# A change to a kernel

A Trainium2 kernel in raw Bass. Each change is traced through the code before it is run; then its result is given, and at the end why.

## The inputs

From the reference program:

~~~python
kernel_name = 'mk_gps_d2_gnn_r8_6b84e8'
~~~

The reference program's inputs, by name, type and shape:

~~~text
x: float32 [1250, 768]
src: int32 [20000]
dst: int32 [20000]
L0_gnn_W: float32 [64, 64]
L0_gnn_attn_l: float32 [1, 12, 64]
L0_gnn_attn_r: float32 [1, 12, 64]
L0_gnn_W_res: float32 [64, 64]
L0_mix_w_qkv: float32 [768, 2304]
L0_mix_w_proj: float32 [768, 768]
L0_mix_b_proj: float32 [768]
L0_ffn_router_w: float32 [8, 768]
L0_ffn_router_b: float32 [8]
L0_ffn_expert_w: float32 [8, 768, 768]
L0_ffn_expert_b: float32 [8, 768]
L1_gnn_W1: float32 [768, 768]
L1_gnn_b1: float32 [768]
L1_gnn_W2: float32 [768, 768]
L1_gnn_b2: float32 [768]
L1_mix_w_qkv: float32 [768, 2304]
L1_mix_w_proj: float32 [768, 768]
L1_mix_b_proj: float32 [768]
L1_ffn_Wg: float32 [8, 768]
L1_ffn_bg: float32 [8]
L1_ffn_W1: float32 [8, 768, 384]
L1_ffn_b1: float32 [8, 384]
L1_ffn_W2: float32 [8, 384, 768]
L1_ffn_b2: float32 [8, 768]
~~~

## The kernel

This version passes the check below. Parts that the changes do not touch are left out, as marked.

~~~python
import concourse.bass as bass
from concourse import mybir
F32 = mybir.dt.float32
FR = mybir.dt.float32r
BF16 = mybir.dt.bfloat16
F16 = mybir.dt.float16
I32 = mybir.dt.int32
U32 = mybir.dt.uint32
ALU = mybir.AluOpType
ACT = mybir.ActivationFunctionType
AX = mybir.AxisListType
P = 128
N = 1250
NT, T = 10, 125
C = 768
KC = C // P
E = 20000
ET = E // T
H, D = 12, 64
NP = H // 2
DW = D + 1
AR = 44
NE = 8
FH = 384
KT = NT * 2
ET_MAX = (2 * N + NE * (P - 1)) // P
ET_MAX += ET_MAX % 2
# ... lines 28 to 34 stand in the diff
LN_EPS = 1e-5
SLOPE = 0.2
TINY = 1e-37
# ... lines 38 to 45 stand in the diff
class Jobs:
    def __init__(self):
        self.owner, self.at = [], {}
    def add(self, name, owners):
        self.at[name] = len(self.owner)
        self.owner += owners
    def filled(self, m):
        return sum(o is not None for o in self.owner[:m + 1])
    def emptied(self, who, m):
        return sum(o == who for o in self.owner[:m + 1])
def plan_jobs():
# ... lines 57 to 81 left out
            j.add(f"proj0_{t - 1}", [v] * 2)
# ... lines 83 to 90 stand in the diff
            for c in range(len(QC)):
                j.add(f"lnt2_{2 * c}", [a] * 2)
                j.add(f"lnt2_{2 * c + 1}", [a] * 2)
# ... lines 94 to 106 stand in the diff
    J = plan_jobs()
    cursor = [(nc.sbuf_base + 63) // 32 * 32]
    def sb(name, shape, dt=F32):
        n = 1
        for s in shape[1:]:
            n *= s
        n *= 2 if dt in (BF16, F16) else 4
        t = nc.alloc_sbuf_tensor_at(name, shape, dt, offset=cursor[0])
        cursor[0] += (n + 31) // 32 * 32
        return t[:]
    PS = nc.alloc_psum_tensor("PS", [P, 8, 512], F32)[:]
    X = sb("X", [T, NT, C])
    xt_base = cursor[0]
    XT = sb("XT", [P, KC, N])
    at_base = cursor[0]
    AT = sb("AT", [T, NT, N], FR)
    ident = sb("ident", [P, P])
    ones = sb("ones", [P, P])
    onesr = sb("onesr", [P, P], FR)
    stats = sb("stats", [T, NT, 12])
    mv = sb("mv", [T, NT, 2])
    std = sb("std", [T, NT])
    rstd = sb("rstd", [T, NT])
# ... lines 130 to 136 left out
    io128 = sb("io128", [T, P], BF16)
# ... lines 138 to 143 stand in the diff
    XN = sb("XN", [T, XNB, C])
    cursor[0] = top - XNB * C * 4
    ARW = sb("ARW", [AR, N])
    cursor[0] = top - XNB * C * 4
# ... lines 148 to 152 left out
    cursor[0] = top - XNB * C * 4 - 8192
# ... lines 154 to 164 left out
    cursor[0] = base
# ... lines 166 to 171 left out
    cursor[0] = small
    QT = sb("QT", [P, KC, N])
    cursor[0] = at_base
    KR = sb("KR", [T, NT, C])
    TQ = sb("TQ", [P, 2, 2, 418])
    BB = sb("BB", [T, C])
# ... lines 178 to 180 left out
    cursor[0] = base
    RBS1 = sb("RB_1", [T, 2, DMAX])
    cursor[0] = base
# ... lines 184 to 194 left out
    cursor[0] = top - XNB * C * 4 - 8192 - 3904
# ... lines 196 to 207 left out
    cursor[0] = base + 5024
    WR = sb("WR", [T, WSLOTS, 2, DMAX])
    RBS += [RBS1, sb("RB_2", [T, 2, DMAX])]
    N1 = sb("N1", [T, 4, P])
# ... lines 212 to 219 stand in the diff
    SELB = sb("SELB", [T, NT + 1, NE])
# ... lines 221 to 238 left out
    cursor[0] = xt_base
# ... lines 240 to 243 left out
    cursor[0] = at_base
# ... lines 245 to 249 left out
    cursor[0] = small
    QK = sb("QK", [P, KC, N])
    K2 = sb("K2", [P, 2, 418])
    JK = sb("JK", [P, 2, 418])
    yg_base = cursor[0]
    YG1 = sb("YG1", [T, YB[1], C])
    assert cursor[0] <= top - XNB * C * 4
    cursor[0] = yg_base
    BB1 = sb("BB1", [T, 2, C])
    assert cursor[0] <= top - XNB * C * 4
    cursor[0] = top - XNB * C * 4 - YB[3] * C * 4
# ... lines 261 to 263 left out
    cursor[0] = gt_base
# ... lines 265 to 268 left out
    assert cursor[0] <= gt_base + NT * 2 * H * 4
# ... lines 270 to 280 stand in the diff
    w_in = [sem("w_in0"), sem("w_in1")]
    consts = sem("consts")
    pe_filled, act_emptied, dve_emptied = sem("pe_filled"), sem("act_emptied"), sem("dve_emptied")
    ln_var, ln_std, xn_ready = sem("ln_var"), sem("ln_std"), sem("xn_ready")
    wide_ready, edge_f, ranged, table_ready = sem("wide_ready"), sem("edge_f"), sem("ranged"), sem("table_ready")
    oh_ready, oh_free, acc_done, arow_ready, tr_filled, tr_emptied = (sem(s) for s in (
        "oh_ready", "oh_free", "acc_done", "arow_ready", "tr_filled", "tr_emptied"))
    vz_ready, gmax_ready, arw_ready, r_exp, r_out, f_ready = (sem(s) for s in (
        "vz_ready", "gmax_ready", "arw_ready", "r_exp", "r_out", "f_ready"))
    wbd_ready, wbd_zero, iota_done = sem("wbd_ready"), sem("wbd_zero"), sem("iota_done")
    w_ready, w_left, acc_full, ut_ready, fin_pe, rdn_ready, n1_ready, fin_dve, pool_step = (sem(s) for s in (
        "w_ready", "w_left", "acc_full", "ut_ready", "fin_pe", "rdn_ready", "n1_ready", "fin_dve", "pool_step"))
    rb_in = [sem(f"rb_in{b}") for b in range(RSLOTS)]
    kexp, qexp, kvb_zero = sem("kexp"), sem("qexp"), sem("kvb_zero")
    gexp_in, gexp_out, gates_ready = sem("gexp_in"), sem("gexp_out"), sem("gates_ready")
    w_used, sum_step = sem("w_used"), sem("sum_step")
# ... lines 297 to 302 stand in the diff
    y_cleared = sem("y_cleared")
    stage_done = sem("stage_done")
    xn_out = [sem(f"xn_out{b}") for b in range(XNB)]
    sel_ready, ranked, tab_ready, y_all = sem("sel_ready"), sem("ranked"), sem("tab_ready"), sem("y_all")
    eb_in, experts_done = sem("eb_in"), sem("experts_done")
    yg_in = {L: [sem(f"yg_in{L}{b}") for b in range(YB[L])] for L in (1, 3)}
    xg_in, turned_n, xgt_ready, y_filled, y_free, ys_out, yg_used, hid_filled, hid_summed, hid_ready, ht_filled, \
        ht_ready = ({L: [sem(f"{n}{L}{b}") for b in range(2)] for L in (1, 3)} for n in (
# ... lines 311 to 318 left out
    def xn_stores(L, b):
        return 32 * (len(range(b, NT, XNB)) * (1 if L == 1 else 2))
# ... lines 321 to 336 left out
    U_EW, U_MIX1, U_GCN, U_FF = 4, 12, 16, 18
# ... lines 338 to 341 left out
    last = lambda name, n: J.at[name] + n - 1
# ... lines 343 to 346 left out
    def _(sp):
        sp.dma_start(EI[:, 0:2, :], src.rearrange("(a p e) -> p a e", a=2, p=80)).then_inc(e_in, 16)
        sp.dma_start(EI[:, 2:4, :], dst.rearrange("(a p e) -> p a e", a=2, p=80)).then_inc(e_in, 16)
        def x_group(g):
            t0, t1 = XGROUPS[g]
            xs = x[t0 * T:t1 * T, :].rearrange("(t p) c -> p t c", p=T)
# ... lines 353 to 369 left out
        def unit_left(u):
            sp.wait_ge(pe_filled, J.filled(used[u]))
# ... lines 372 to 381 left out
        load(1)
# ... lines 383 to 388 stand in the diff
            sp.dma_start(WBD[o:o + D, P + o:P + o + D], gWresT).then_inc(wbd_ready, 16)
# ... lines 390 to 397 left out
        for u, (c, p) in enumerate(UNITS):
# ... lines 399 to 401 left out
            if u >= RSLOTS:
                sp.wait_ge(w_ready, 20 * (u - RSLOTS + 1))
# ... lines 404 to 411 stand in the diff
        expert_loads(1, U_EW, U_MIX1)
        sp.wait_ge(experts_done, 1)
        load(U_MIX1)
        sp.wait_ge(pe_filled, J.filled(J.at["q1_0"]))
        load(U_MIX1 + 1)
        sp.wait_ge(stage_done, 2)
        sp.dma_start(BB1[:, 0, :], b2.partition_broadcast(T)).then_inc(mix_bias, 16)
        sp.dma_start(BB1[:, 1, :], bp1.partition_broadcast(T)).then_inc(mix_bias, 16)
# ... lines 420 to 422 left out
        sp.wait_ge(stage_done, 3)
        sp.dma_start(B1C, b1c).then_inc(misc_in, 16)
        unit_left(U_GCN)
        load(U_GCN + 1)
# ... lines 427 to 434 stand in the diff
        expert_loads(3, U_FF, len(units))
        for t in range(NT):
            sp.wait_ge(yg_used[3], summed(3, 2 * t + 1))
            sp.dma_start(out[t * T:t * T + PA, :], X[0:PA, t, :]).then_inc(stored, 16)
            sp.dma_start(out[t * T + PA:(t + 1) * T, :], X[PA:T, t, :]).then_inc(stored, 16)
        sp.wait_ge(stored, 32 * NT)
    @block.gpsimd
    def _(pool):
        nc.gpsimd.memset(ident, 0.0).then_inc(pool_step, 1)
# ... lines 444 to 451 left out
        nc.gpsimd.iota(gidx_i, pattern=[[T, 2], [T, NT]], base=0, channel_multiplier=0).then_inc(consts, 1)
# ... lines 453 to 458 stand in the diff
            pool.drain()
            nc.gpsimd.tensor_copy(IDX[:, b:b + 1], IDXF[:, b:b + 1])
            pool.drain()
            nc.gpsimd.indirect_dma_start(out=XG[:, b, :], out_offset=None, in_=xn_d,
                                         in_offset=bass.IndirectOffsetOnAxis(ap=IDX[:, b:b + 1], axis=0)
                                         ).then_inc(xg_in[L][b], 16)
        def gathers(L, k):
            ahead = 1 if L == 1 else 2
            pool.wait_ge(tab_ready, k)
            for b in range(XNB):
                pool.wait_ge(xn_out[b], xn_stores(L, b))
# ... lines 470 to 489 left out
    def _(pe):
        def begin(m):
            for k in range(m - 8, -1, -1):
                if k % 8 == m % 8 and J.owner[k]:
                    pe.wait_ge(act_emptied if J.owner[k] == "act" else dve_emptied, J.emptied(J.owner[k], k))
                    break
            return bank(m)
        def transpose_tile(L, t, m):
            pe.wait_ge(xn_ready, L * NT + t + 1)
            for b in range(2):
                ps = begin(m + b)
                for k in range(3):
# ... lines 502 to 513 stand in the diff
        def rows(m0, lhsT, w, t, halves=2, last_inc=None):
            for b in range(halves):
                ps = begin(m0 + b)
                for k in range(KC):
                    last = nc.tensor.matmul(ps[0:T, 0:HC], lhsT[:, k, t * T:(t + 1) * T], w[:, k, b * HC:(b + 1) * HC],
                                            start=(k == 0), stop=(k == KC - 1))
                last.then_inc(pe_filled, 1)
        def columns(m0, w, rhs):
            for q in range(KC):
                for c, (o, n) in enumerate(CH):
# ... lines 524 to 527 left out
                    last.then_inc(pe_filled, 1)
        pe.wait_ge(consts, 1)
        pe.wait_ge(edge_f, 1)
        ps = begin(0)
# ... lines 532 to 535 left out
        ps = begin(J.at["spans"])
# ... lines 537 to 541 left out
        ps = begin(J.at["rng"])
        nc.tensor.transpose(ps[0:1, 0:2 * NT], rng, ident[0:2 * NT, 0:2 * NT]).then_inc(pe_filled, 1)
        pe.wait_ge(gw_in, 48)
        ps = begin(J.at["attn_vec"])
# ... lines 546 to 569 left out
        ps = begin(J.at["att_max"])
# ... lines 571 to 663 left out
        def turned_unit(u):
# ... lines 665 to 667 left out
            if u:
                pe.wait_ge(fin_dve, u)
            for j in range(2):
                for i in range(nt):
                    nc.tensor.transpose(PS[0:T, 4 + j, i * DW:(i + 1) * DW], UT[:, u % 2, j, i * T:(i + 1) * T],
                                        ident[0:DW, 0:DW])
            for i in range(nt):
                t = t0 + i
# ... lines 676 to 681 stand in the diff
                k = u * NT + s
                for j in range(2):
                    if s == 0 and u >= 2:
                        pe.wait_ge(ut_ready, 2 * (u - 2) + j + 1)
                    pe.wait_ge(w_ready, 2 * k + j + 1)
# ... lines 687 to 690 left out
                if s < NT - 1:
# ... lines 692 to 708 stand in the diff
            n = NT * NE
            nc.tensor.matmul(ps[0:T, 0:n], before, SEL.rearrange("p t e -> p (t e)"), start=True, stop=False)
            nc.tensor.matmul(ps[0:T, 0:n], ones[0:T, 0:T], SELB[:, 0:NT, :].rearrange("p t e -> p (t e)"), start=False, stop=True)
            nc.tensor.matmul(ps[0:T, n:n + NE], ones[0:T, 0:T], SELB[:, NT, :], start=True, stop=True).then_inc(pe_filled, 1)
# ... lines 713 to 717 left out
            last.then_inc(pe_filled, 1)
            m = J.at[f"tokens{L}"]
            pe.wait_ge(act_emptied, J.emptied("act", m))
            pe.wait_ge(dve_emptied, J.emptied("dve", m))
# ... lines 722 to 734 left out
        def weights_of(L, n, u0):
            e = nc.tensor.value_load(TAB[0:1, 0, bass.ds(n, 1)], min_val=0, max_val=NE - 1)
            c = copies[u0]
# ... lines 738 to 744 stand in the diff
        def expert0(n, a):
# ... lines 746 to 765 left out
        for c, (o, n) in enumerate(QC):
# ... lines 767 to 769 left out
            pe.wait_ge(act_emptied, J.emptied("act", J.at[f"lnt2_{2 * c + 1}"] + 1))
            for q in range(KC):
                ps = begin(J.at[f"q1_{c}"] + q)
                for k in range(KC):
                    last = nc.tensor.matmul(ps[:, 0:n], w[:, k, q * P:(q + 1) * P], XT[:, k, o:o + n],
                                            start=(k == 0), stop=(k == KC - 1))
# ... lines 776 to 797 stand in the diff
        pe.wait_ge(hf_hi, 20)
        pe.wait_ge(hf_used, 20)
        for q in range(KC):
            for c, (o, n) in enumerate(CH):
# ... lines 802 to 806 left out
                last.then_inc(pe_filled, 1)
        w = weights(U_GCN + 1)
        pe.wait_ge(h1_ready, 18)
# ... lines 810 to 825 stand in the diff
        FC = FH // P
# ... lines 827 to 867 left out
    def _(act):
# ... lines 869 to 886 stand in the diff
        def turned_tile(L, t):
            for b in range(2):
                ps = full(J.at[f"lnt{L}_{t}"] + b)
                nc.scalar.activation(XT[:, 3 * b:3 * b + 3, t * T:(t + 1) * T],
                                     ps[:, 0:3 * T].rearrange("p (k n) -> p k n", k=3), ACT.Copy).then_inc(act_emptied, 1)
# ... lines 892 to 937 left out
        def empty_round(r):
# ... lines 939 to 946 left out
            else:
                w = min(4 * q + 4, NT) - 4 * q
                nc.scalar.activation(AT[:, 4 * q:4 * q + w, g * T:(g + 1) * T],
                                     ps[:, 0:w * T].rearrange("p (s n) -> p s n", s=w), ACT.Copy).then_inc(tr_emptied, 1)
        round_of = {key: r for r, key in enumerate(TRR)}
        act.wait_ge(iota_done, 1)
        nc.scalar.activation(F[:, :, :, D:D + 1], P2.unsqueeze(3), ACT.Copy).then_inc(f_ready, 1)
        for g in range(NT):
# ... lines 955 to 959 left out
            for c, (o, n) in enumerate(CH):
                nc.scalar.activation(AROW[:, g % 2, o:o + n], PS[0:T, 3 * (g % 2) + c, 0:n], ACT.Copy).then_inc(arow_ready, 1)
            if g >= 1:
                for q in range(3):
# ... lines 964 to 969 stand in the diff
                act.wait_ge(acc_full, 2 * u + j + 1)
                if u >= 2 and j == 0:
# ... lines 972 to 977 stand in the diff
            for j in range(2):
                for i in range(nt):
# ... lines 980 to 985 stand in the diff
        def columns_of(L, n, a):
# ... lines 987 to 990 left out
            for b in range(2):
                nc.scalar.activation(XGT[:, a, 3 * b:3 * b + 3, :], PS[:, b0 + b, 0:3 * P].rearrange("p (k n) -> p k n", k=3),
                                     ACT.Copy)
            nc.scalar.drain().then_inc(xgt_ready[L], 1)
# ... lines 995 to 1002 stand in the diff
        nc.scalar.drain().then_inc(y_free[1], 2)
# ... lines 1004 to 1012 left out
        def q1_column(c, q):
# ... lines 1014 to 1017 left out
            nc.scalar.drain().then_inc(act_emptied, 1)
# ... lines 1019 to 1028 left out
        for r in range(18):
# ... lines 1030 to 1035 left out
            nc.scalar.activation(JK[:, r % 2, 0:n], ps[:, 0:n], ACT.Copy, accum_out=SQK[:, 0, q, c:c + 1])
# ... lines 1037 to 1044 stand in the diff
                ps = full(J.at[name] + r)
                if 20 * k + r >= 2:
                    act.wait_ge(hf_used, 20 * k + r - 1)
# ... lines 1048 to 1054 stand in the diff
            q, c = r // 3, r % 3
            o, n = CH[c]
# ... lines 1057 to 1063 stand in the diff
        nc.scalar.drain().then_inc(y_free[3], 1)
# ... lines 1065 to 1071 left out
        def hidden_columns(n):
            act.wait_ge(ht_filled[3], n + 2)
            act.wait_ge(y_filled[3], n + 1)
            nc.scalar.activation(HT, PS[:, 4, 0:FH].rearrange("p (k n) -> p k n", k=FH // P), ACT.Copy).then_inc(ht_ready[3], 1)
# ... lines 1076 to 1086 left out
    def _(dve):
        def full(m):
# ... lines 1089 to 1113 stand in the diff
        V.memset(sel44, 0.0)
# ... lines 1115 to 1129 left out
        ps = full(0)
        V.tensor_copy(ES.rearrange("p a b -> p (a b)"), ps[0:T, 0:320]).then_inc(dve_emptied, 1)
# ... lines 1132 to 1151 left out
        ps = full(J.at["spans"])
# ... lines 1153 to 1155 left out
        ps = full(J.at["rng"])
# ... lines 1157 to 1174 left out
        V.tensor_tensor_scan(out=span[:, 4, :], data0=span[:, 3, :], data1=span[:, 5, :], initial=0.0, op0=ALU.add, op1=ALU.add)
# ... lines 1176 to 1180 left out
        ps = full(J.at["attn_vec"])
# ... lines 1182 to 1184 left out
        step = AR + 2
# ... lines 1186 to 1193 left out
        def spread_of(L, t):
            for b in range(2):
                V.bn_stats(stats[:, t, 6 * b:6 * b + 6], X[:, t, b * HC:(b + 1) * HC])
            V.drain()
            V.bn_aggr(mv[:, t, :], stats[:, t, :])
            V.drain()
            V.tensor_scalar(std[:, t:t + 1], mv[:, t, 1:2], LN_EPS, None, ALU.add).then_inc(ln_var, 1)
        def normal(L, t):
            dve.wait_ge(ln_std, LN_AT[L] + t + 1)
# ... lines 1203 to 1209 stand in the diff
            for g, (t0, t1) in enumerate(XGROUPS):
# ... lines 1211 to 1216 left out
        for t in range(NT):
# ... lines 1218 to 1221 left out
            for b in range(2):
# ... lines 1223 to 1225 left out
                V.scalar_tensor_tensor(out=KR[:, t, b * HC:(b + 1) * HC], in0=ps[0:T, 0:HC], scalar=0.0,
                                       in1=TK[:, n % 2, :], op0=ALU.max, op1=ALU.add).then_inc(dve_emptied, 1)
        for c, (o, n) in enumerate(CH):
            ps = full(J.at["att_rows"] + c)
            V.tensor_reduce(gmax[:, c:c + 1], ps[0:H, 0:n], AX.X, ALU.max)
            V.tensor_copy(ARW[:, o:o + n], ps[0:AR, 0:n]).then_inc(dve_emptied, 1)
# ... lines 1232 to 1234 left out
        for p in range(NP):
# ... lines 1236 to 1240 left out
            V.drain().then_inc(dve_emptied, 1)
        ps = full(J.at["att_max"])
        V.tensor_copy(gcol, ps[0:AR, 0:1]).then_inc(dve_emptied, 1)
        V.drain()
        V.tensor_scalar(ARW[0:H, :], ARW[0:H, :], gcol[0:H, :], None, ALU.subtract)
        V.tensor_scalar(ARW[32:32 + H, :], ARW[32:32 + H, :], gcol[32:32 + H, :], 0.0, ALU.add, ALU.max)
# ... lines 1247 to 1252 stand in the diff
                                   op0=ALU.max, op1=ALU.add).then_inc(dve_emptied, 1)
        V.drain()
        def normal_rows(t):
            for b in range(2):
# ... lines 1257 to 1260 left out
                if b == 0 and t >= 3:
                    dve.wait_ge(pe_filled, J.filled(J.at[f"lint{t - 3}"] + 1))
                V.tensor_tensor(LO[:, t % 3, b * HC:(b + 1) * HC].rearrange("p (k r d) -> p k r d", k=3, r=2),
                                ps[:, :, 0:P].rearrange("p k (r d) -> p k r d", r=2),
                                ld.unsqueeze(3).to_broadcast([T, 3, 2, D]), ALU.mult).then_inc(lo_ready, 1)
                V.drain().then_inc(dve_emptied, 1)
        def add_tile(name, t):
            for b in range(2):
                ps = full(J.at[name] + b)
                xs = X[:, t, b * HC:(b + 1) * HC]
                V.tensor_tensor(xs, ps[0:T, 0:HC], xs, ALU.add).then_inc(dve_emptied, 1)
        def add_rows(name, n=20):
            for r in range(n):
                t, b = r // 2, r % 2
                ps = full(J.at[name] + r)
                xs = X[:, t, b * HC:(b + 1) * HC]
                V.tensor_tensor(xs, ps[0:T, 0:HC], xs, ALU.add).then_inc(dve_emptied, 1)
# ... lines 1278 to 1280 left out
        for t in range(NT):
            if t + 2 < NT:
                normal_rows(t + 2)
# ... lines 1284 to 1292 stand in the diff
        V.tensor_copy(iota, iota_i)
# ... lines 1294 to 1319 left out
        def add_unit(u):
            c, p = UNITS[u]
            t0, nt = DCH[c]
            dve.wait_ge(n1_ready, u + 1)
            z = N1[:, 0:nt, :]
            V.tensor_tensor(z, z, PS[0:T, 6, 0:nt * P].rearrange("p (t c) -> p t c", t=nt), ALU.add)
# ... lines 1326 to 1331 stand in the diff
            for s in range(NT):
# ... lines 1333 to 1339 left out
                for j in range(2):
                    h = 2 * p + j
# ... lines 1342 to 1366 stand in the diff
            step(V.reciprocal(r(2), r(1)))
            step(V.tensor_tensor(g(2), g(1), spread(2), ALU.mult))
# ... lines 1369 to 1440 left out
            V.tensor_tensor(TOK, TOKF, ps[:, ETC:2 * ETC], ALU.add).then_inc(dve_emptied, 1)
            V.drain().then_inc(tab_ready, 1)
        def expert_rows(L, n, a, i):
# ... lines 1444 to 1447 left out
            V.tensor_tensor(YS[:, a, :].rearrange("p (b c) -> p b c", b=2), PS[:, b0:b0 + 2, 0:HC],
                            EBB[L][:, bass.ds(e, 1), :].rearrange("p a (b c) -> p (a b) c", b=2), ALU.add).then_inc(y_free[L], 1)
        def weighted(L, t, n):
            q = 2 * t + n
# ... lines 1452 to 1459 stand in the diff
        with nc.vector.Fori(0, turns1) as i:
            for a in range(2):
                expert_rows(1, i * 2 + a, a, i)
        for t in range(NT):
# ... lines 1464 to 1466 left out
            if t:
                normal(2, t - 1)
            V.drain()
# ... lines 1470 to 1475 stand in the diff
            dve.wait_ge(act_emptied, J.emptied("act", J.at["k1"] + r))
            V.tensor_tensor(QK[:, q, o:o + n], QK[:, q, o:o + n], K2[:, r % 2, 0:n], ALU.mult).then_inc(k2_used, 1)
        V.tensor_reduce(S4[:, 0:3:2, :], SQQ, AX.X, ALU.add)
# ... lines 1479 to 1485 left out
        V.scalar_tensor_tensor(out=SC[:, 4], in0=SC[:, 2], scalar=float(N), in1=SC[:, 3], op0=ALU.mult, op1=ALU.add)
# ... lines 1487 to 1491 left out
        for r in range(18):
            q, c = r // 3, r % 3
            o, n = CH[c]
# ... lines 1495 to 1521 stand in the diff
                dve.wait_ge(hf_hi, 20 * k + r + 1)
                V.tensor_tensor(HH[:, 1, t, b * HC:(b + 1) * HC], HF[:, b, :],
                                HH[:, 0, t, b * HC:(b + 1) * HC].bitcast(F32), ALU.subtract).then_inc(hf_used, 1)
        low_parts(0)
        for r in range(18):
            o, n = CH[r % 3]
            ps = full(J.at["agg1"] + r)
            if r >= 2:
# ... lines 1530 to 1544 stand in the diff
        def hidden_bias(n, a):
# ... lines 1546 to 1565 left out
def kernel(x, src, dst, L0_gnn_W, L0_gnn_attn_l, L0_gnn_attn_r, L0_gnn_W_res, L0_mix_w_qkv, L0_mix_w_proj,
# ... lines 1567 to 1588 left out
    xn_d = nc.dram_tensor("xn_rows", (N, C), F32).ap()
    y_d = nc.dram_tensor("expert_rows", (ET_MAX * P, C), F32).ap()
    graph_transformer(nc, xn_d, y_d, out=out, **args)
    r = _run(nc, [arrays], core_ids=[0])
    return r.results[0]["out_x"]
~~~

## The check

Each version is built for the chip and then run in the instruction-level simulator with its race detector on. The run must end, and the outputs must be finite and agree with the reference within bounds. A version can fail by a data race, a semaphore race, a deadlock, NaN or inf, wrong values, a read of memory that it has not written, or a refusal by the build. The simulator fills memory that was never written with NaN and refuses most reads of bytes that still belong to an earlier tile.

## Change 1, to the kernel above

~~~diff
--- before.py
+++ after.py
@@ -28,7 +28,7 @@
 ETC = ET_MAX + 2
 CH = [(0, 418), (418, 416), (834, 416)]
 XNB = 3
-LN_AT = {0: 0, 1: NT + 1, 2: NT + 1, 3: 2 * NT + 2}
+LN_AT = {L: L * NT for L in range(4)}
 PA = 112
 XGROUPS = [(0, 2), (2, 6), (6, 10)]
 HC = C // 2
@@ -38,8 +38,11 @@
 SLOTS = 4
 WSLOTS = 4
 RSLOTS = 3
-DCH = [(0, 4), (4, 3), (7, 3)]
+DCH = [(0, 4), (4, 4), (8, 2)]
 UNITS = [(c, p) for c in range(len(DCH)) for p in range(NP)]
+LATE = DCH[-1][0]
+LN1_IN = {(c + 1) * NP + 1 + i: DCH[c][0] + i for c in range(len(DCH) - 1) for i in range(DCH[c][1])}
+LG_AT = 384
 DMAX = 4 * T
 QC = [(o, 250) for o in range(0, N, 250)]
 YB = {1: 4, 3: 7}
@@ -83,8 +86,8 @@
     j.add(f"proj0_{NT - 1}", [v] * 2)
     for L in (1, 2, 3):
         if L in (1, 3):
-            j.add(f"lnt{L}", [a] * 20)
-            j.add(f"route{L}", [v])
+            if L == 1:
+                j.add("deg", [a])
             j.add(f"rank{L}", [v])
             j.add(f"tokens{L}", [v])
         else:
@@ -94,13 +97,18 @@
                 j.add(f"q1_{c}", [a] * KC)
             j.add("k1", [a] * 18)
             j.add("v1", [v] * 18)
+            j.add("dinv", [v] * 3)
             j.add("proj1", [v] * 20)
-            j.add("deg", [v] * 3)
-            j.add("dinv", [v] * 3)
             j.add("conv1", [a] * 20)
             j.add("agg1", [v] * 18)
             j.add("conv2", [a] * 20)
-            j.add("agg2", [v] * 20)
+            for t in range(NT + 3):
+                if t < NT:
+                    j.add(f"agg2_{t}", [v] * 2)
+                if 2 <= t < NT + 2:
+                    j.add(f"lnt3_{t - 2}", [a] * 2)
+                if t >= 3:
+                    j.add(f"lg3_{t - 3}", [v])
     return j
 def graph_transformer(nc, xn_d, y_d, x, src, dst, gW, gWT, gWresT, attnT, w0, wp0, bp0, rwT, rb, ewT, eb,
                       W1, b1c, W2, b2, w1, wp1, bp1, fgT, fbg, fW1, fb1, fW2, fb2, out):
@@ -138,6 +146,10 @@
     before = sb("before", [T, T])
     IDXA = sb("IDXA", [T, KT], U32)
     GW = sb("GW", [T, 2, NT])
+    RWS = sb("RWS", [P, 2, KC, NE])
+    RBI = sb("RBI", [T, 2, NE])
+    LG = sb("LG", [T, NT, NE])
+    DT = sb("DT", [T, NT])
     base = cursor[0]
     top = nc.sbuf_usable_end // 32 * 32
     cursor[0] = top - XNB * C * 4
@@ -212,8 +224,6 @@
     RDN = sb("RDN", [T, 2, 4])
     assert cursor[0] <= rb_base, (cursor[0], rb_base)
     cursor[0] = small
-    RW = sb("RW", [P, KC, NE])
-    RB = sb("RB", [T, NE])
     RS = sb("RS", [T, 10, NT, NE])
     R1 = sb("R1", [T, 8, NT])
     SEL = sb("SEL", [T, NT, NE])
@@ -270,11 +280,17 @@
     EBB = {1: EBB1, 3: EBB3}
     cursor[0] = base + KC * C * 4
     HH = sb("HH", [T, 2, NT, C], FR)
+    hf_base = cursor[0]
+    assert hf_base >= yg_base + 2 * C * 4
     HF = sb("HF", [T, 2, HC])
-    DB = sb("DB", [P, N])
-    DT = sb("DT", [T, NT])
     TA = sb("TA", [P, 2, 418])
     B1C = sb("B1C", [P, KC])
+    assert cursor[0] <= top - 5024, cursor[0]
+    cursor[0] = hf_base
+    DG = sb("DG", [T, NT, T])
+    assert cursor[0] <= top - XNB * C * 4
+    cursor[0] = top - 5024
+    DB = sb("DB", [P, N])
     sem = nc.alloc_semaphore
     x_in = [sem(f"x_in{g}") for g in range(len(XGROUPS))]
     e_in, gw_in, c_in = sem("e_in"), sem("gw_in"), sem("c_in")
@@ -297,6 +313,8 @@
     k2_ready, k2_used, deg_sum, deg_root, hf_hi, hf_used, h1_ready, loops = (sem(s) for s in (
         "k2_ready", "k2_used", "deg_sum", "deg_root", "hf_hi", "hf_used", "h1_ready", "loops"))
     lo_ready = sem("lo_ready")
+    tn_filled, tn_emptied, lg_filled, lg_emptied, dg_ready = (sem(s) for s in (
+        "tn_filled", "tn_emptied", "lg_filled", "lg_emptied", "dg_ready"))
     norm_in, norm_out = sem("norm_in"), sem("norm_out")
     mix_bias, small_in, done, stored = sem("mix_bias"), sem("small_in"), sem("done"), sem("stored")
     misc_in = sem("misc_in")
@@ -383,6 +401,9 @@
         x_group(1)
         x_group(2)
         sp.dma_start(BB, bp0.partition_broadcast(T)).then_inc(mix_bias, 16)
+        for n, (w, b) in enumerate(((rwT, rb), (fgT, fbg))):
+            sp.dma_start(RWS[:, n], w.rearrange("(k p) e -> p k e", p=P)).then_inc(small_in, 16)
+            sp.dma_start(RBI[:, n], b.partition_broadcast(T)).then_inc(small_in, 16)
         sp.wait_ge(wbd_zero, 1)
         for o in (0, D):
             sp.dma_start(WBD[o:o + D, o:o + D], gWT).then_inc(wbd_ready, 16)
@@ -404,8 +425,6 @@
             sp.dma_start(RBS[u % RSLOTS][:, :, 0:nt * T],
                          rows_d[2 * p:2 * p + 2, t0 * T:(t0 + nt) * T].partition_broadcast(T)).then_inc(rb_in[u % RSLOTS], 16)
         sp.wait_ge(stage_done, 1)
-        sp.dma_start(RW, rwT.rearrange("(k p) e -> p k e", p=P)).then_inc(small_in, 16)
-        sp.dma_start(RB, rb.partition_broadcast(T)).then_inc(small_in, 16)
         load(U_EW)
         load(U_EW + 1)
         sp.dma_start(EBB1, eb.partition_broadcast(P)).then_inc(eb_in, 16)
@@ -427,8 +446,6 @@
         unit_left(U_GCN + 1)
         load(U_FF)
         sp.wait_ge(stage_done, 4)
-        sp.dma_start(RW, fgT.rearrange("(k p) e -> p k e", p=P)).then_inc(small_in, 16)
-        sp.dma_start(RB, fbg.partition_broadcast(T)).then_inc(small_in, 16)
         load(U_FF + 1)
         sp.dma_start(BH, fb1.partition_broadcast(P)).then_inc(eb_in, 16)
         sp.dma_start(EBB3, fb2.partition_broadcast(P)).then_inc(eb_in, 16)
@@ -453,6 +470,10 @@
         nc.gpsimd.iota(tidx_i, pattern=[[80, 2]], base=0, channel_multiplier=1).then_inc(consts, 1)
         pool.wait_ge(pe_filled, J.filled(J.at[f"proj0_{NT - 1}"] + 1))
         nc.gpsimd.iota(iota_i, pattern=[[1, N]], base=0, channel_multiplier=0).then_inc(consts, 1)
+        pool.wait_ge(w_ready, 2 * NT * len(UNITS))
+        for t in range(NT):
+            d = AT[:, t, t * T:(t + 1) * T]
+            nc.gpsimd.tensor_tensor(d, d.bitcast(F32), ident[0:T, 0:T], ALU.add).then_inc(loops, 1)
         def gather(L, n, b):
             tok = TOK[:, bass.ds(n, 1)]
             nc.gpsimd.tensor_tensor(IDXF[:, b:b + 1], tok, ones[:, 0:1], ALU.mult)
@@ -502,12 +523,6 @@
                     last = nc.tensor.transpose(ps[:, k * T:(k + 1) * T],
                                                XN[:, t % XNB, (3 * b + k) * P:(3 * b + k + 1) * P], ident[0:T, 0:T])
                 last.then_inc(pe_filled, 1)
-        def transposes(L):
-            for t in range(NT):
-                transpose_tile(L, t, J.at[f"lnt{L}"] + 2 * t)
-        def xt_ready(L):
-            m = J.at[f"lnt{L}"] + 19
-            pe.wait_ge(act_emptied, J.emptied("act", m))
         def weights(u):
             pe.wait_ge(w_in[slot_of[u]], arrived(u))
             return W3[slot_of[u]]
@@ -676,6 +691,28 @@
                 last = nc.tensor.matmul(PS[0:T, 6, i * P:(i + 1) * P], XT[:, p, t * T:(t + 1) * T], WBD[:, P:],
                                         start=True, stop=True)
             last.then_inc(fin_pe, 1)
+        pe.wait_ge(small_in, 64)
+        def turned_half(t, b):
+            if b == 0:
+                pe.wait_ge(xn_ready, LN_AT[1] + t + 1)
+                if 0 < t < LATE:
+                    pe.wait_ge(lg_emptied, t)
+            elif t < LATE:
+                pe.wait_ge(tn_emptied, 2 * t + 1)
+            ps = PS[:, 7 if t < LATE else 2 * (t - LATE) + b, :]
+            for k in range(3):
+                last = nc.tensor.transpose(ps[:, k * T:(k + 1) * T],
+                                           XN[:, t % XNB, (3 * b + k) * P:(3 * b + k + 1) * P], ident[0:T, 0:T])
+            last.then_inc(tn_filled, 1)
+        def logits(n, ps, t):
+            for k in range(KC):
+                last = nc.tensor.matmul(ps, XT[:, k, t * T:(t + 1) * T], RWS[:, n, k, :], start=(k == 0), stop=(k == KC - 1))
+            return last
+        def logits1(t):
+            pe.wait_ge(tn_emptied, 2 * t + 2)
+            if t:
+                pe.wait_ge(lg_emptied, t)
+            logits(0, PS[0:T, 7, LG_AT + t * NE:LG_AT + (t + 1) * NE], t).then_inc(lg_filled, 1)
         for u, (c, p) in enumerate(UNITS):
             n = DCH[c][1] * T
             for s in range(NT):
@@ -692,17 +729,27 @@
                     last.then_inc(w_left, 1)
                 if s == 3 and u:
                     turned_unit(u - 1)
+                if u in LN1_IN:
+                    t = LN1_IN[u]
+                    if s in (5, 7):
+                        turned_half(t, (s - 5) // 2)
+                    if s == 9:
+                        logits1(t)
         turned_unit(len(UNITS) - 1)
-        pe.wait_ge(fin_dve, len(UNITS))
+        for t in range(LATE, NT):
+            for b in range(2):
+                turned_half(t, b)
+        for t in range(LATE, NT):
+            logits1(t)
+        pe.wait_ge(lg_emptied, NT)
+        pe.wait_ge(loops, NT)
+        ps = begin(J.at["deg"])
+        for t in range(NT):
+            for s in range(NT):
+                last = nc.tensor.matmul(ps[0:T, 2 * t:2 * t + 2], AT[:, s, t * T:(t + 1) * T], onesr[0:T, 0:2],
+                                        start=(s == 0), stop=(s == NT - 1))
+        last.then_inc(pe_filled, 1)
         def route(L):
-            xt_ready(L)
-            pe.wait_ge(small_in, 32 if L == 1 else 64)
-            ps = begin(J.at[f"route{L}"])
-            for t in range(NT):
-                for k in range(KC):
-                    last = nc.tensor.matmul(ps[0:T, t * NE:(t + 1) * NE], XT[:, k, t * T:(t + 1) * T], RW[:, k, :],
-                                            start=(k == 0), stop=(k == KC - 1))
-            last.then_inc(pe_filled, 1)
             k = 1 if L == 1 else 2
             pe.wait_ge(sel_ready, k)
             ps = begin(J.at[f"rank{L}"])
@@ -738,7 +785,6 @@
             pe.wait_ge(w_in[0], (e // 2) * (16 * c) + arrived(u0))
             pe.wait_ge(w_in[1], ((e + 1) // 2) * (16 * c) + (arrived(u0 + 1) - 16 * c))
             return e % 2
-        transposes(1)
         route(1)
         pe.wait_ge(tab_ready, 1)
         turns1 = nc.tensor.value_load(TAB[0:1, 2, 0:1], min_val=1, max_val=ET_MAX // 2)
@@ -776,22 +822,16 @@
                 last.then_inc(pe_filled, 1)
         for n, name in ((1, "k1"), (2, "v1")):
             columns(J.at[name], weights(U_MIX1 + n), XT)
-        w = weights(U_MIX1 + 3)
-        pe.wait_ge(dve_emptied, J.emptied("dve", J.at["proj1"] - 1))
-        for t in range(NT):
-            rows(J.at["proj1"] + 2 * t, QK, w, t)
-        pe.wait_ge(loops, 1)
-        for c, (o, n) in enumerate(CH):
-            ps = begin(J.at["deg"] + c)
-            for s in range(NT):
-                last = nc.tensor.matmul(ps[:, 0:n], onesr[0:T, :], AT[:, s, o:o + n], start=(s == 0), stop=(s == NT - 1))
-            last.then_inc(pe_filled, 1)
-        pe.wait_ge(deg_root, 2)
+        pe.wait_ge(dg_ready, 1)
         for q in range(3):
             ps = begin(J.at["dinv"] + q)
             for t in range(4 * q, min(4 * q + 4, NT)):
-                last = nc.tensor.transpose(ps[0:T, (t % 4) * P:(t % 4 + 1) * P], DB[:, t * T:(t + 1) * T], ident)
+                last = nc.tensor.matmul(ps[:, (t % 4) * T:(t % 4 + 1) * T], ones[0:T, :], DG[:, t, :], start=True, stop=True)
             last.then_inc(pe_filled, 1)
+        w = weights(U_MIX1 + 3)
+        pe.wait_ge(dve_emptied, J.emptied("dve", J.at["v1"] + 17))
+        for t in range(NT):
+            rows(J.at["proj1"] + 2 * t, QK, w, t)
         w = weights(U_GCN)
         for t in range(NT):
             rows(J.at["conv1"] + 2 * t, XT, w, t)
@@ -810,16 +850,22 @@
         for t in range(NT):
             rows(J.at["conv2"] + 2 * t, XT, w, t)
         pe.wait_ge(hf_used, 40)
-        for t in range(NT):
-            for b in range(2):
-                ps = begin(J.at["agg2"] + 2 * t + b)
-                for s in range(NT):
-                    for v in range(2):
-                        last = nc.tensor.matmul(ps[0:T, 0:HC], AT[:, s, t * T:(t + 1) * T],
-                                                HH[:, v, s, b * HC:(b + 1) * HC],
-                                                start=(s + v == 0), stop=(s == NT - 1 and v == 1))
-                last.then_inc(pe_filled, 1)
-        transposes(3)
+        for t in range(NT + 3):
+            if t < NT:
+                for b in range(2):
+                    ps = begin(J.at[f"agg2_{t}"] + b)
+                    for s in range(NT):
+                        for v in range(2):
+                            last = nc.tensor.matmul(ps[0:T, 0:HC], AT[:, s, t * T:(t + 1) * T],
+                                                    HH[:, v, s, b * HC:(b + 1) * HC],
+                                                    start=(s + v == 0), stop=(s == NT - 1 and v == 1))
+                    last.then_inc(pe_filled, 1)
+            if 2 <= t < NT + 2:
+                transpose_tile(3, t - 2, J.at[f"lnt3_{t - 2}"])
+            if t >= 3:
+                pe.wait_ge(act_emptied, J.emptied("act", J.at[f"lnt3_{t - 3}"] + 1))
+                ps = begin(J.at[f"lg3_{t - 3}"])
+                logits(1, ps[0:T, 0:NE], t - 3).then_inc(pe_filled, 1)
         route(3)
         pe.wait_ge(tab_ready, 2)
         turns3 = nc.tensor.value_load(TAB[0:1, 2, 0:1], min_val=1, max_val=ET_MAX // 2)
@@ -869,18 +915,6 @@
         def full(m):
             act.wait_ge(pe_filled, J.filled(m))
             return bank(m)
-        def transposed(L):
-            act.wait_ge(ln_var, LN_AT[L])
-            nc.scalar.activation(std, std, ACT.Sqrt).then_inc(ln_std, 1)
-            for t in range(NT):
-                if L in (1, 3):
-                    act.wait_ge(xn_ready, L * NT + t + 1)
-                    act.dma_start(xn_d[t * T:t * T + PA, :], XN[0:PA, t % XNB, :]).then_inc(xn_out[t % XNB], 16)
-                    act.dma_start(xn_d[t * T + PA:(t + 1) * T, :], XN[PA:T, t % XNB, :]).then_inc(xn_out[t % XNB], 16)
-                for b in range(2):
-                    ps = full(J.at[f"lnt{L}"] + 2 * t + b)
-                    nc.scalar.activation(XT[:, 3 * b:3 * b + 3, t * T:(t + 1) * T],
-                                         ps[:, 0:3 * T].rearrange("p (k n) -> p k n", k=3), ACT.Copy).then_inc(act_emptied, 1)
         def root(L, t):
             act.wait_ge(ln_var, LN_AT[L] + t + 1)
             nc.scalar.activation(std[:, t:t + 1], std[:, t:t + 1], ACT.Sqrt).then_inc(ln_std, 1)
@@ -964,6 +998,16 @@
                     empty_round(round_of["at", g - 1, q])
         for q in range(3):
             empty_round(round_of["at", NT - 1, q])
+        def keep_rows(L, t):
+            b = t % XNB
+            act.wait_ge(xn_ready, L * NT + t + 1)
+            act.dma_start(xn_d[t * T:t * T + PA, :], XN[0:PA, b, :]).then_inc(xn_out[b], 16)
+            act.dma_start(xn_d[t * T + PA:(t + 1) * T, :], XN[PA:T, b, :]).then_inc(xn_out[b], 16)
+        def empty_half(t, b):
+            act.wait_ge(tn_filled, 2 * t + b + 1)
+            ps = PS[:, 7 if t < LATE else 2 * (t - LATE) + b, :]
+            nc.scalar.activation(XT[:, 3 * b:3 * b + 3, t * T:(t + 1) * T],
+                                 ps[:, 0:3 * T].rearrange("p (k n) -> p k n", k=3), ACT.Copy).then_inc(tn_emptied, 1)
         for u, (c, p) in enumerate(UNITS):
             nt = DCH[c][1]
             for j in range(2):
@@ -972,6 +1016,8 @@
                     act.wait_ge(fin_pe, u - 1)
                 nc.scalar.activation(UT[:, u % 2, j, 0:nt * T], PS[0:DW, 2 * (u % 2) + j, 0:nt * T],
                                      ACT.Copy).then_inc(ut_ready, 1)
+            if u + 1 in LN1_IN:
+                root(1, LN1_IN[u + 1])
             act.wait_ge(rdn_ready, u + 1)
             if u:
                 act.wait_ge(fin_dve, u)
@@ -980,6 +1026,16 @@
                     nc.scalar.activation(N1[:, i, j * D:(j + 1) * D], PS[0:T, 4 + j, i * DW:i * DW + D], ACT.Copy,
                                          scale=RDN[:, j, i:i + 1])
             nc.scalar.drain().then_inc(n1_ready, 1)
+            if u + 1 in LN1_IN:
+                keep_rows(1, LN1_IN[u + 1])
+                for b in range(2):
+                    empty_half(LN1_IN[u + 1], b)
+        for t in range(LATE, NT):
+            root(1, t)
+        for t in range(LATE, NT):
+            keep_rows(1, t)
+            for b in range(2):
+                empty_half(t, b)
         def route(k):
             act.wait_ge(gexp_in, k)
             nc.scalar.activation(RS[:, 1], RS[:, 0], ACT.Exp).then_inc(gexp_out, 1)
@@ -995,8 +1051,10 @@
         def store(L, n, a):
             act.wait_ge(y_free[L], n + (3 if L == 1 else 2))
             act.dma_start(y_d[bass.ds(n * P, P), :], YS[:, a, :]).then_inc(ys_out[L][a], 16)
-        transposed(1)
         route(1)
+        ps = full(J.at["deg"])
+        nc.scalar.activation(DT, ps[0:T, 0:2 * NT:2], ACT.Sqrt).then_inc(deg_root, 1)
+        nc.scalar.drain().then_inc(act_emptied, 1)
         act.wait_ge(tab_ready, 1)
         turns1 = nc.scalar.value_load(TAB[0:1, 2, 0:1], min_val=1, max_val=ET_MAX // 2)
         act.wait_ge(y_cleared, 16)
@@ -1037,8 +1095,6 @@
             nc.scalar.drain().then_inc(act_emptied, 1)
         act.wait_ge(norm_in, 1)
         nc.scalar.activation(SC[:, 0:2], S4[:, 2:4], ACT.Sqrt).then_inc(norm_out, 1)
-        act.wait_ge(deg_sum, 1)
-        nc.scalar.activation(DB, DB, ACT.Sqrt).then_inc(deg_root, 1)
         def scaled_rows(name, k):
             for r in range(20):
                 t, b = r // 2, r % 2
@@ -1048,7 +1104,6 @@
                 nc.scalar.activation(HF[:, b, :], ps[0:T, 0:HC], ACT.Copy, scale=DT[:, t:t + 1]).then_inc(act_emptied, 1)
                 nc.scalar.drain()
                 nc.scalar.activation(HH[:, 0, t, b * HC:(b + 1) * HC], HF[:, b, :], ACT.Copy).then_inc(hf_hi, 1)
-        act.wait_ge(dve_emptied, J.emptied("dve", J.at["dinv"] + 2))
         scaled_rows("conv1", 0)
         act.wait_ge(misc_in, 16)
         for r in range(18):
@@ -1057,7 +1112,13 @@
             act.wait_ge(dve_emptied, J.emptied("dve", J.at["agg1"] + r))
             nc.scalar.activation(XT[:, q, o:o + n], TA[:, r % 2, 0:n], ACT.Relu, bias=B1C[:, q:q + 1]).then_inc(h1_ready, 1)
         scaled_rows("conv2", 1)
-        transposed(3)
+        root(3, 0)
+        for t in range(NT + 1):
+            if t + 1 < NT:
+                root(3, t + 1)
+            if t:
+                keep_rows(3, t - 1)
+                turned_tile(3, t - 1)
         route(2)
         act.wait_ge(tab_ready, 2)
         turns3 = nc.scalar.value_load(TAB[0:1, 2, 0:1], min_val=1, max_val=ET_MAX // 2)
@@ -1089,25 +1150,6 @@
             dve.wait_ge(pe_filled, J.filled(m))
             return bank(m)
         V = nc.vector
-        def layer_norm(L):
-            for t in range(NT):
-                for b in range(2):
-                    V.bn_stats(stats[:, t, 6 * b:6 * b + 6], X[:, t, b * HC:(b + 1) * HC])
-            V.drain()
-            for t in range(NT):
-                V.bn_aggr(mv[:, t, :], stats[:, t, :])
-            V.drain()
-            V.tensor_scalar(std, mv[:, :, 1], LN_EPS, None, ALU.add).then_inc(ln_var, 1)
-            dve.wait_ge(ln_std, LN_AT[L])
-            V.reciprocal(rstd, std)
-            V.drain()
-            for t in range(NT):
-                if t >= XNB:
-                    dve.wait_ge(pe_filled, J.filled(J.at[f"lnt{L}"] + 2 * (t - XNB) + 1))
-                    if L in (1, 3):
-                        dve.wait_ge(xn_out[t % XNB], xn_stores(L, t % XNB) - xn_stores(1, t % XNB) + 32 * (t // XNB))
-                V.tensor_scalar(XN[:, t % XNB, :], X[:, t, :], mv[:, t, 0:1], rstd[:, t:t + 1], ALU.subtract,
-                                ALU.mult).then_inc(xn_ready, 1)
         V.memset(ones, 1.0)
         V.memset(WBD, 0.0).then_inc(wbd_zero, 1)
         V.memset(vz, 0.0)
@@ -1203,7 +1245,13 @@
             V.reciprocal(rstd[:, t:t + 1], std[:, t:t + 1])
             V.drain()
             if t >= XNB:
-                dve.wait_ge(pe_filled, J.filled(J.at[f"lnt{L}_{t - XNB}"] + 1))
+                if L == 1:
+                    dve.wait_ge(tn_filled, 2 * (t - XNB) + 2)
+                else:
+                    dve.wait_ge(pe_filled, J.filled(J.at[f"lnt{L}_{t - XNB}"] + 1))
+                if L in (1, 3):
+                    b = t % XNB
+                    dve.wait_ge(xn_out[b], xn_stores(L, b) - xn_stores(1, b) + 32 * (t // XNB))
             V.tensor_scalar(XN[:, t % XNB, :], X[:, t, :], mv[:, t, 0:1], rstd[:, t:t + 1], ALU.subtract,
                             ALU.mult).then_inc(xn_ready, 1)
         def x_arrived(t):
@@ -1247,6 +1295,9 @@
         V.drain().then_inc(arw_ready, 1)
         for r in range(18):
             o, n = CH[r % 3]
+            if r == 9:
+                dve.wait_ge(mix_bias, 16)
+                V.tensor_tensor(X, X, BB.unsqueeze(1).to_broadcast([T, NT, C]), ALU.add)
             ps = full(J.at[f"q0_{r // 3}"] + r % 3)
             dve.wait_ge(qexp, r + 1)
             V.scalar_tensor_tensor(out=QT[:, r // 3, o:o + n], in0=ps[:, 0:n], scalar=0.0, in1=TQ[:, r % 4 // 2, r % 2, 0:n],
@@ -1284,9 +1335,6 @@
             if t:
                 add_tile(f"proj0_{t - 1}", t - 1)
         add_tile(f"proj0_{NT - 1}", NT - 1)
-        dve.wait_ge(mix_bias, 16)
-        V.drain()
-        V.tensor_tensor(X, X, BB.unsqueeze(1).to_broadcast([T, NT, C]), ALU.add)
         V.drain()
         dve.wait_ge(consts, 9)
         V.memset(zeros, 0.0)
@@ -1326,6 +1374,11 @@
             V.drain()
             xs = X[:, t0:t0 + nt, p * P:(p + 1) * P]
             V.scalar_tensor_tensor(out=xs, in0=z, scalar=0.0, in1=xs, op0=ALU.max, op1=ALU.add).then_inc(fin_dve, 1)
+        dve.wait_ge(small_in, 64)
+        def bias_logits(t):
+            dve.wait_ge(lg_filled, t + 1)
+            V.tensor_tensor(LG[:, t, :], PS[0:T, 7, LG_AT + t * NE:LG_AT + (t + 1) * NE], RBI[:, 0, :],
+                            ALU.add).then_inc(lg_emptied, 1)
         for u, (c, p) in enumerate(UNITS):
             t0, nt = DCH[c]
             dve.wait_ge(rb_in[u % RSLOTS], 16 * (u // RSLOTS + 1))
@@ -1342,25 +1395,36 @@
                     V.scalar_tensor_tensor(out=WR[:, k % WSLOTS, j, 0:nt * T], in0=RBS[u % RSLOTS][:, j, 0:nt * T],
                                            scalar=U[:, s, h:h + 1], in1=AT[:, s, t0 * T:(t0 + nt) * T].bitcast(F32),
                                            op0=ALU.max, op1=ALU.mult).then_inc(w_ready, 1)
+                if u in LN1_IN and s == 1:
+                    V.drain()
+                    spread_of(1, LN1_IN[u])
+                if u in LN1_IN and s == 3:
+                    normal(1, LN1_IN[u])
                 if u and s == 6:
                     denominators(u - 1)
+                if u - 1 in LN1_IN and s == 4:
+                    bias_logits(LN1_IN[u - 1])
                 if u and s == 9:
                     add_unit(u - 1)
         denominators(len(UNITS) - 1)
         add_unit(len(UNITS) - 1)
+        V.drain()
+        for t in range(LATE, NT):
+            spread_of(1, t)
+        for t in range(LATE, NT):
+            normal(1, t)
+        for t in range(LATE, NT):
+            bias_logits(t)
         V.drain().then_inc(stage_done, 1)
         def route(L, k, normalised):
-            ps = full(J.at[f"route{L}"])
             g = lambda n: RS[:, n]
             r = lambda n: GW[:, n - 3, :] if n in (3, 4) else R1[:, n, :]
             spread = lambda n: r(n).unsqueeze(2).to_broadcast([T, NT, NE])
             prefb = pref.unsqueeze(1).to_broadcast([T, NT, NE])
             def step(ins):
                 V.drain()
-            step(V.tensor_tensor(g(0), ps[0:T, 0:NT * NE].rearrange("p (t e) -> p t e", e=NE),
-                                 RB.unsqueeze(1).to_broadcast([T, NT, NE]), ALU.add).then_inc(dve_emptied, 1))
-            step(V.tensor_reduce(r(0), g(0), AX.X, ALU.max))
-            step(V.tensor_tensor(g(0), g(0), spread(0), ALU.subtract))
+            step(V.tensor_reduce(r(0), LG, AX.X, ALU.max))
+            step(V.tensor_tensor(g(0), LG, spread(0), ALU.subtract))
             V.drain().then_inc(gexp_in, 1)
             dve.wait_ge(gexp_out, k)
             step(V.tensor_reduce(r(1), g(1), AX.X, ALU.add))
@@ -1452,8 +1516,7 @@
             dve.wait_ge(yg_in[L][q % YB[L]], 16 * (q // YB[L] + 1))
             V.scalar_tensor_tensor(out=X[:, t, :], in0=YG[L][:, q % YB[L], :], scalar=GW[:, n, t:t + 1], in1=X[:, t, :],
                                    op0=ALU.mult, op1=ALU.add).then_inc(yg_used[L], 1)
-        layer_norm(1)
-        dve.wait_ge(small_in, 32)
+        V.drain()
         route(1, 1, True)
         dve.wait_ge(eb_in, 16)
         turns1 = nc.vector.value_load(TAB[0:1, 2, 0:1], min_val=1, max_val=ET_MAX // 2)
@@ -1470,6 +1533,12 @@
             spread_of(2, t)
         V.drain().then_inc(stage_done, 1)
         normal(2, NT - 1)
+        dve.wait_ge(deg_root, 1)
+        V.reciprocal(DT, DT)
+        V.drain()
+        for t in range(NT):
+            V.tensor_scalar(DG[:, t, :], ident[0:T, 0:T], DT[:, t:t + 1], None, ALU.mult)
+        V.drain().then_inc(dg_ready, 1)
         for r in range(18):
             q, c = r // 3, r % 3
             o, n = CH[c]
@@ -1495,27 +1564,17 @@
             ps = full(J.at["v1"] + r)
             V.scalar_tensor_tensor(out=QK[:, q, o:o + n], in0=ps[:, 0:n], scalar=SC[:, 5, q:q + 1], in1=QK[:, q, o:o + n],
                                    op0=ALU.mult, op1=ALU.mult).then_inc(dve_emptied, 1)
+        for q in range(3):
+            ps = full(J.at["dinv"] + q)
+            w = min(4 * q + 4, NT) - 4 * q
+            V.tensor_copy(DB[:, 4 * q * T:(4 * q + w) * T], ps[:, 0:w * T]).then_inc(dve_emptied, 1)
         V.drain()
         dve.wait_ge(mix_bias, 48)
         for b in range(2):
             V.tensor_tensor(X, X, BB1[:, b, :].unsqueeze(1).to_broadcast([T, NT, C]), ALU.add)
             V.drain()
         add_rows("proj1")
-        for t in range(NT):
-            d = AT[:, t, t * T:(t + 1) * T]
-            V.tensor_tensor(d, d.bitcast(F32), ident[0:T, 0:T], ALU.add)
-        V.drain().then_inc(loops, 1)
         V.drain().then_inc(stage_done, 1)
-        for c, (o, n) in enumerate(CH):
-            ps = full(J.at["deg"] + c)
-            V.tensor_copy(DB[:, o:o + n], ps[:, 0:n]).then_inc(dve_emptied, 1)
-        V.drain().then_inc(deg_sum, 1)
-        dve.wait_ge(deg_root, 1)
-        V.reciprocal(DB, DB).then_inc(deg_root, 1)
-        for q in range(3):
-            ps = full(J.at["dinv"] + q)
-            w = min(4 * q + 4, NT) - 4 * q
-            V.tensor_copy(DT[:, 4 * q:4 * q + w].unsqueeze(2), ps[0:T, 0:w * P].rearrange("p (t n) -> p t n", t=w)[:, :, 0:1]).then_inc(dve_emptied, 1)
         def low_parts(k):
             for r in range(20):
                 t, b = r // 2, r % 2
@@ -1530,15 +1589,23 @@
                 dve.wait_ge(h1_ready, r - 1)
             V.tensor_tensor(TA[:, r % 2, 0:n], ps[:, 0:n], DB[:, o:o + n], ALU.mult).then_inc(dve_emptied, 1)
         low_parts(1)
-        for r in range(20):
-            t, b = r // 2, r % 2
-            ps = full(J.at["agg2"] + r)
-            xs = X[:, t, b * HC:(b + 1) * HC]
-            V.scalar_tensor_tensor(out=xs, in0=ps[0:T, 0:HC], scalar=DT[:, t:t + 1], in1=xs, op0=ALU.mult,
-                                   op1=ALU.add).then_inc(dve_emptied, 1)
-        V.drain().then_inc(stage_done, 1)
-        layer_norm(3)
-        dve.wait_ge(small_in, 64)
+        for t in range(NT + 1):
+            if t < NT:
+                for b in range(2):
+                    ps = full(J.at[f"agg2_{t}"] + b)
+                    xs = X[:, t, b * HC:(b + 1) * HC]
+                    V.scalar_tensor_tensor(out=xs, in0=ps[0:T, 0:HC], scalar=DT[:, t:t + 1], in1=xs, op0=ALU.mult,
+                                           op1=ALU.add).then_inc(dve_emptied, 1)
+                V.drain()
+                if t == NT - 1:
+                    V.drain().then_inc(stage_done, 1)
+                spread_of(3, t)
+            if t:
+                normal(3, t - 1)
+            for n in ([t - 3] if 3 <= t < NT else list(range(NT - 3, NT)) if t == NT else []):
+                ps = full(J.at[f"lg3_{n}"])
+                V.tensor_tensor(LG[:, n, :], ps[0:T, 0:NE], RBI[:, 1, :], ALU.add).then_inc(dve_emptied, 1)
+        V.drain()
         route(3, 2, False)
         dve.wait_ge(eb_in, 48)
         turns3 = nc.vector.value_load(TAB[0:1, 2, 0:1], min_val=1, max_val=ET_MAX // 2)
~~~

### Trace

1. Hunks in order.
 - `LN_AT` becomes 0/10/20/30. `DCH` becomes (0,4),(4,4),(8,2), with new `LATE`, `LN1_IN` and `LG_AT`.
 - Job plan: `lnt1` and `route` leave, one ACT-owned `deg` arrives, `dinv` moves before `proj1`, and `agg2`/`lnt3`/`lg3` interleave.
 - SBUF: `RWS`, `RBI`, `LG`, `DT` go before `base`; `RW`/`RB` leave `small`; `DG` aliases `HF`/`TA`; `DB` moves to `top - 5024`.
 - Semaphores: `tn_*`, `lg_*`, `dg_ready`.
 - SP: all router loads come early. Pool: adds `ident` to `AT`.
 - PE, ACT, DVE: LN1 runs inside the unit loop, and the degree path is rewritten.
 - DVE: the `BB` add moves to r = 9 of the q0 loop.

2. Constants. `LATE` = 8. `LN1_IN` is {7:0, 8:1, 9:2, 10:3, 13:4, 14:5, 15:6, 16:7}. Chunk 0 is units 0 to 5, and `add_unit(5)` runs at u=6, s=9. `spread_of(1, 0)` runs at u=7, s=1, after `V.drain()`, so X tile 0 is final. Tiles 4 to 7 close at u=12, s=9, and u=13 starts them. Tiles 8 and 9 follow `add_unit(17)`. Widths are 500 fp32 in banks 0 to 3 and 4·128 = 512 in bank 6, each within one bank.

3. Does the LN1 handshake hang? Take u=8, t=1.
 - ACT in iteration 7 finishes the UT copies, then `root(1, 1)` waits `ln_var` 12, which DVE gives at u=8, s=1. ACT has not yet met `rdn_ready`, so DVE's `normal` at s=3 gets `ln_std` 12.
 - PE runs `turned_unit(7)` at s=3. At s=5 it waits `xn_ready` 12 (given) and `lg_emptied` 1, which is `bias_logits(0)` at DVE u=8, s=4. That needs `logits1(0)` from PE u=7, s=9, already behind.
 - At s=7 PE waits `tn_emptied` 3. ACT reaches it after `rdn_ready` 8 from DVE s=6, which depends only on `turned_unit(7)`.
 - At s=9 PE waits `tn_emptied` 4, which follows the half issued at s=7. DVE's `add_unit(7)` needs `n1_ready` 8, raised before `keep_rows`.
 No cycle appears. For u=16 (t=7), the logits are consumed at u=17, s=4.

4. Does bank 7 collide? The halves write columns 0 to 374 and the logits use 384 to 463. The Trainium skill's PSUM page says disjoint columns of one bank still collide between engines, so each hand-over matters. Half 0 waits `lg_emptied` t. Half 1 waits `tn_emptied` 2t+1. Logits wait `tn_emptied` 2t+2. DVE reads after `lg_filled` t+1. Only one engine holds the bank at a time. No accumulation group is open there when another starts. Late tiles use banks 0 to 3, whose last UT read precedes `n1_ready` 18, `add_unit(17)` and `xn_ready` 19. Closed.

5. Are XN and XT overwritten while live? For t=3, DVE waits `tn_filled` 2 and `xn_out[0]` 32, the two 16s of tile 0's stores. `turned_unit(5)` reads XT tiles 0 to 3 on PE at u=6, before the u=7 transposes that let ACT write them. Late XT columns follow `turned_unit(17)`. XN now lives during the units. `ARW` shares it but feeds the rows before that stage; other occupants are in omitted allocations, so this is a residual risk.

6. Early `BB`: DVE waits `mix_bias` 16, the first of the 48, before its read, and the drains before `add_tile` order X. `RWS`/`RBI` are four DMAs, and both readers wait the full 64.

7. `AT` on Pool: `pool.wait_ge(w_ready, 2 * NT * len(UNITS))` is 360, exactly all DVE reads of `AT` in the units. Operands are SBUF, which Pool may access, and each core updates its own partitions in place. PE waits `loops` 10 before `deg`. The float32r output keeps the type the DVE version wrote.

8. Degree. `AT` as stationary against two columns of ones sums the same partitions and s as the old form, per destination node. Ten sequential closed groups share a bank, so clearing bits harms no finished data. ACT reads every second column, takes the root into `DT`, and its drain raises `act_emptied` once, matching `[a]`. DVE waits `deg_root` 1, inverts, drains and builds diagonals. `ones`ᵀ·`DG` puts dinv[j] on all 128 partitions, as agg1 needs. At most 500 columns fit the bank.

9. The removed ACT wait on `dinv` before `conv1`: what protects `DT`, `DG` and `BB1`? PE waits `dg_ready` before dinv, and conv1 follows in PE order, so ACT's `full` on conv1 implies the inverse and the end of the `DG` reads. `HH` covers `QK` and `BB1`. conv1's first bank predecessor is proj1+12, and DVE empties that after both drained `BB1` additions. PE's `QK` reads also precede conv1. Ordered.

10. `DB` and XN overlap. `DB` is written after v1, past the LN2 transposes, and last read in agg1. LN3 writes XN only after `low_parts(1)`. `TA`/`HF` may reach into XN. `hf_hi` 40 shows that ACT's last `HF` read is over, and conv2 followed `h1_ready` 18. `HH`, still live, ends at `hf_base`, which the `DG` assertion keeps below XN.

11. Space. Permanent growth is 384+64+320+64 = 832 bytes. The GCN end was base+79872+3072+5024+64+3344+32 = base+91408. It becomes base'+86320+5024 = base'+91344, 768 bytes higher in absolute terms. The new `DG` bound needs base'+79872+5024+9216 = base'+94112 ≤ top. Several allocations are omitted, so the bound cannot be totalled.

12. LN3 interleave. DVE's emptied order is agg2_t then lg3_{t-3}, with 7, 8, 9 at the end, as in the plan. PE iteration t needs `normal(3, t-2)`, done at DVE iteration t-1, whose root came in ACT iteration t-3. For a middle t=6, agg2's bank predecessor is lnt3_2, copied in ACT iteration 3; lnt3_4 needs lg3_1 (DVE iteration 4) and agg2_5's first half; lg3_3 needs ACT's tile 3, after `root(3, 5)` from DVE iteration 5. All are earlier. Last, `normal(3, 9)` needs lnt3_6 and tile 6's store. `xn_out` waits start from the L1 total plus 32·(t//3). No cycle.

13. Forecast: no printed line fails. The riskiest access is PE and ACT sharing bank 7 with DVE, closed by `pe.wait_ge(lg_emptied, t)` together with the `tn_emptied` waits. What remains is the omitted allocations, where an overlap could show as a data race or a refused read and a shortage as a refused build.

Verdict before the run: it passes the check (chance of passing: 77 in 100).

### Result

The version passed the check. It also gave the right result on a Trainium2 chip.

## Why change 1 passed

A near version failed with a data race:

~~~text
RaceCondition: Single-core race (core 0)
READ(X_49) without proper synchronization with prior op WRITE(X_49) which is DVE instruction #794, but this READ is only synchronized with DVE instructions through #793.
Prior Instruction I-10100 : DVE TensorScalarPtr out=[dt.float32@X_49_set+640:[[7680, 125], [768, 4], [1, 128]]] in=[dt.float32@N1_123_set:[[512, 125], [1, 512]], 0, dt.float32@X_49_set+640:[[7680, 125], [768, 4], [1, 128]]] op0=AluOpType.max reverse0=False op1=AluOpType.add reverse1=False apply_transpose=False is_tensor_scalar_addr=False is_scalar_tensor_tensor=True is_tensor_tensor_scan=False negate_second_output=False  update:S[fin_dve]++1
[cut]
~~~

From that version to this one:

~~~diff
--- before.py
+++ after.py
@@ -1011,8 +1011,4 @@
         for u, (c, p) in enumerate(UNITS):
             nt = DCH[c][1]
-            if u - 1 in LN1_IN:
-                keep_rows(1, LN1_IN[u - 1])
-                for b in range(2):
-                    empty_half(LN1_IN[u - 1], b)
             for j in range(2):
                 act.wait_ge(acc_full, 2 * u + j + 1)
@@ -1031,4 +1027,8 @@
                                          scale=RDN[:, j, i:i + 1])
             nc.scalar.drain().then_inc(n1_ready, 1)
+            if u + 1 in LN1_IN:
+                keep_rows(1, LN1_IN[u + 1])
+                for b in range(2):
+                    empty_half(LN1_IN[u + 1], b)
         for t in range(LATE, NT):
             root(1, t)
@@ -1397,4 +1397,5 @@
                                            op0=ALU.max, op1=ALU.mult).then_inc(w_ready, 1)
                 if u in LN1_IN and s == 1:
+                    V.drain()
                     spread_of(1, LN1_IN[u])
                 if u in LN1_IN and s == 3:
~~~

The reported race turns on X. `add_unit` ends by writing X with `op0=ALU.max, op1=ALU.add`, and the only printed `V.drain()` near that write stands before it. One unit later `spread_of(1, LN1_IN[u])` reads the same rows with `bn_stats` on the same engine. The new `V.drain()` under `if u in LN1_IN and s == 1:` separates them.

The near version lacks that line. The other part of the diff moves `keep_rows` and `empty_half` on ACT, and neither of them touches X. The message names a write at `X_49_set+640` over four tiles: p·P = 640 gives p = 5, and no tile offset gives chunk 0. That is `add_unit(5)`, run at u = 6, s = 9. The reader's text is cut; it is likely `bn_stats` of tile 0 at u = 7, s = 1. "Only synchronized with DVE instructions through #793" says the read is not ordered behind #794.

The message gives the rule: program order on DVE does not order this read. The Trainium skill's VectorE page agrees that the automatic pipeline flush does not make a same-engine read-after-write safe. It also measured that one intervening DVE op removes the stale read, and four `w_ready` writes lie between here. Message and page thus differ on harm, and no chip run of the near version is shown.

The trace in hindsight. The forecast was right. Step 2 decided the reported race: "after `V.drain()`, so X tile 0 is final" is the line the near version lacks. Step 13 ranked bank 7 as riskiest instead.

Step 11 has false byte counts. It adds `TA` as "3344", but `sb` rounds 2·418·4 = 3344 up to 3360. So "base+91408" is 91424, "base'+86320" is 86336 and "base'+91344" is 91360. The 768-byte difference and the `DG` need of 94112 stand.

Step 10 is half wrong that "`TA`/`HF` may reach into XN". `HF` takes 3072 bytes from `hf_base`, and the assertion after `DG` keeps the 5024 bytes from `hf_base` below `XN`, so only `TA` and `B1C` may reach it. The ordering that the step gives still holds.

Step 5's doubt about `XN` neighbours and step 11's space total rested on omitted allocations. The build and the clean simulator run settle space and races there. The chip's right result is separate evidence.

To carry over. When a layer norm is moved in between DVE steps that update its input in place, check that a drain or wait stands after the last update and before the first statistics read, even on the same engine.
